# A change to a kernel

A Trainium2 kernel in raw Bass. Each change is traced through the code before it is run; then its result is given, and at the end why.

## The inputs

From the reference program:

~~~python
kernel_name = 'mk_prb_d1_jaxref_r4_4b6281'
~~~

The reference program's inputs, by name, type and shape:

~~~text
L0_attn_hidden_states: float32 [1, 2048, 512]
L0_attn_in_proj_w: float32 [2048, 512]
L0_attn_conv_w: float32 [1024, 4]
L0_attn_conv_b: float32 [1024]
L0_attn_x_proj_w: float32 [64, 1024]
L0_attn_dt_proj_w: float32 [1024, 32]
L0_attn_dt_proj_b: float32 [1024]
L0_attn_A: float32 [1024, 16]
L0_attn_D: float32 [1024]
L0_attn_out_proj_w: float32 [512, 1024]
L0_ffn_gate_w: float32 [64, 512]
L0_ffn_w_gate: float32 [64, 512, 352]
L0_ffn_w_up: float32 [64, 512, 352]
L0_ffn_w_down: float32 [64, 352, 512]
L0_ffn_sw_gate: float32 [512, 704]
L0_ffn_sw_up: float32 [512, 704]
L0_ffn_sw_down: float32 [704, 512]
~~~

## The kernel

This version passes the check below. Parts that the changes do not touch are left out, as marked.

~~~python
from contextlib import ExitStack
import concourse.bass as bass
from concourse import mybir
F32 = mybir.dt.float32
I32 = mybir.dt.int32
U32 = mybir.dt.uint32
F32R = mybir.dt.float32r
ALU = mybir.AluOpType
ACT = mybir.ActivationFunctionType
AX = mybir.AxisListType.X
P = 128
T, H = 2048, 512
KH = H // P
CH = 512
NCH = T // CH
TJ = CH // P
DI, NS, RANK, TAPS = 1024, 16, 32, 4
ND = DI // P
STEPS = NCH * ND
E, TOPK, CAP, I = 64, 6, 64, 352
NP = E // 2
# ... lines 22 to 25 left out
XS = H + E
ROWS = T + CAP
GS = 2
NG = NS // GS
EPS = 1e-5
HD = P // 2
NB = 4
DB = P // NB
NM = NS // NB
JD = 4
# ... lines 36 to 41 left out
def stage1(nc, io, keep):
    with ExitStack() as ctx:
        def sb(name, shape, dt=F32):
            return ctx.enter_context(nc.sbuf_tensor(name, shape, dt))
        def ps(name, shape):
            return ctx.enter_context(nc.psum_tensor(name, shape, F32))
        def sem(name):
            return ctx.enter_context(nc.semaphore(name))
        ssm, ident, gidx, sidx = keep["ssm"], keep["ident"], keep["gidx"], keep["sidx"]
        x, win, tile_in = keep["diag"], keep["C"], keep["tile_in"]
# ... lines 52 to 104 left out
        s_xT, s_xnT = sem("xT_in_psum"), sem("xnT_ready")
# ... lines 106 to 113 left out
        s_zps, s_sz, s_szs = sem("gate_in_psum"), sem("silu_gate_ready"), [sem(f"silu_gate_stored{b}") for b in range(2)]
# ... lines 115 to 125 left out
        xn_v = io["xn_d"][0:T, :].rearrange("(c j p) h -> c p j h", p=P, j=TJ)
        block = ctx.enter_context(nc.Block())
        @block.sync
        def _(sp):
# ... lines 130 to 143 left out
            sp.dma_start(io["xn_d"][T:ROWS, :], zero[0:CAP, :]).then_inc(s_zd, 16)
            def clear_sums(n):
                rows = slice(n * P, (n + 1) * P)
                sp.dma_start(io["moe_a"][rows, :], zero[:, 0:H]).then_inc(s_zd, 16)
                sp.dma_start(io["moe_b"][rows, :], zero[:, 0:H]).then_inc(s_zd, 16)
            def store_gates(c, tiles):
                for d in tiles:
                    sp.wait_ge(s_sz, ND * c + d + 1)
                    sp.dma_start(io["sz_d"][ND * c + d], sz[:, d % 2, :]).then_inc(s_szs[d % 2], 16)
            for c in range(NCH):
# ... lines 154 to 157 left out
                if c == NCH - 1:
                    tile_in.load_gate(sp, 0)
                store_gates(c, range(ND // 2))
                if c == NCH - 1:
                    sp.wait_ge(s_val, NCH)
                    tile_in.load_up(sp, 0)
# ... lines 164 to 168 left out
                sp.dma_start(io["xt_d"][0:STEPS].rearrange("(c d) p t -> c p d t", d=ND)[c], xt[:, :, :]).then_inc(s_xts, 16)
                sp.wait_ge(s_ssm, c + 1)
                for h in range(2):
                    own = slice(c * CH + h * CH // 2, c * CH + (h + 1) * CH // 2)
                    sp.dma_start(io["ts_d"][c][:, h * CH // 2:(h + 1) * CH // 2], ssm[E * h:E * h + RANK, :]).then_inc(s_bcs, 16)
                    sp.dma_start(io["bc_d"][:, own], ssm[E * h + RANK:E * h + E, :]).then_inc(s_bcs, 16)
# ... lines 175 to 178 left out
                    for n in range((NCH - 1) * PER_CHUNK, T // P):
                        clear_sums(n)
                if c == NCH - 2:
                    sp.dma_start(keep["A"][:, :, :], io["A"]).then_inc(keep["s_par"], 16)
# ... lines 183 to 190 stand in the diff
            sp.wait_ge(s_xns, 16 * NCH)
            sp.wait_ge(s_xts, 16 * NCH)
            sp.wait_ge(s_xTs, 16 * NCH)
            sp.wait_ge(s_bcs, 64 * NCH)
        @block.gpsimd
        def _(pool):
            pool.memset(zero[:, :], 0.0).then_inc(s_z, 1)
            pool.memset(ident[:, :], 0.0).then_inc(s_ident, 1)
            pool.memset(mhalf[:, :], -0.5).then_inc(s_const, 1)
            pool.wait_ge(s_ident, 1)
            pool.affine_select(out=ident[:, :], in_=ident[:, :], compare_op=ALU.not_equal, fill=1.0, base=0,
# ... lines 202 to 211 left out
            def w_lo(c, n):
                half, d = order[n]
                tile = d if half == "x" else ND + d
# ... lines 215 to 219 left out
            def first_diagonals(k):
                pool.wait_ge(s_bt, 1)
                pool.wait_ge(s_xn, 2 * TJ)
                pool.tensor_tensor(diag[:, k, :].rearrange("p (a r) -> p a r", a=ND), sel[:, :].unsqueeze(1).to_broadcast([P, ND, HD]),
                                   BT[:, k * ND:k * ND + ND].unsqueeze(2).to_broadcast([P, ND, HD]), ALU.mult).then_inc(keep["s_diag"], 1)
            rstds(0)
            pool.tensor_tensor(sel[:, :], ident[:, 0:P // 2], ident[:, P // 2:P], ALU.add).then_inc(keep["s_sel"], 1)
            pool.wait_ge(keep["s_sel"], 2)
            pool.tensor_tensor(sel4[:, :], sel[:, 0:DB], sel[:, DB:HD], ALU.add).then_inc(keep["s_sel"], 1)
# ... lines 229 to 238 left out
        def _(dve):
# ... lines 240 to 260 left out
            def ln_norm(c):
# ... lines 262 to 264 left out
                for j in range(TJ):
                    dve.tensor_scalar(xs[:, j, 0:H], x[:, c * TJ + j, :],
                                      mv[:, j, 0:1], rstd[:, j:j + 1], ALU.subtract, ALU.mult).then_inc(s_xn, 1)
# ... lines 268 to 281 left out
            def scores(c):
# ... lines 283 to 287 left out
                dve.tensor_tensor(xs[:, :, H:XS], ex[:, :, :], rs[:, :].unsqueeze(2).to_broadcast([P, TJ, E]), ALU.mult).then_inc(s_sc, 1)
# ... lines 289 to 296 left out
            def ranks(c):
# ... lines 298 to 305 left out
                dve.tensor_tensor(val[:, :, :], chosen[:, :, :],
                                  tio[:, c * TJ:c * TJ + TJ].unsqueeze(2).to_broadcast([P, TJ, E]), ALU.mult).then_inc(s_val, 1)
# ... lines 308 to 360 left out
            dve.tensor_copy(lid2[:, 0:CAP], lidx[0:NP, :]).then_inc(s_lid, 1)
            dve.tensor_copy(lid2[:, CAP:2 * CAP], lidx[NP:E, :]).then_inc(s_lid, 1)
            dve.wait_ge(s_lps2, 1)
            dve.tensor_copy(gidx[:, 0:NP], pL_gather).then_inc(s_idx, 1)
            dve.tensor_copy(gidx[:, NP:], pL_gather[:, 0:1]).then_inc(s_idx, 1)
# ... lines 366 to 369 left out
        def _(act):
            act.wait_ge(s_w, 64)
            def w_hi(c, n):
# ... lines 373 to 375 left out
                half, d = order[n]
# ... lines 377 to 379 left out
                act.activation(wp[0][:, n % 2, :], win[:, tile, :], ACT.Copy).then_inc(s_whi, 1)
            def take_xT(c):
                act.wait_ge(s_xT, c + 1)
                if c > 0:
                    act.wait_ge(s_xTs, 16 * c)
                act.activation(xnT[:, :, :], pT[:, :, :], ACT.Copy).then_inc(s_xnT, 1)
                act.activation(xp[0][:, c % 2, :, :], pT[:, :, :], ACT.Copy).then_inc(s_xhi, 1)
            def first_tap(c, d):
# ... lines 388 to 390 left out
                act.activation(xt[:, d, :], pIn[bank["x", d]][:, :], ACT.Identity, bias=cb[:, d:d + 1],
                               scale=cw[:, d, TAPS - 1:TAPS]).then_inc(s_acc, 1)
# ... lines 393 to 395 left out
            def silu_gate(c, d):
# ... lines 397 to 400 left out
                act.activation(sz[:, d % 2, :], pIn[bank["gate", d]][:, :], ACT.Silu).then_inc(s_sz, 1)
            def take_V(c):
# ... lines 403 to 405 left out
                act.activation(V[:, CAP:], pV, ACT.Copy).then_inc(s_V, 1)
            def take_BT(c):
                act.wait_ge(s_btps, c + 1)
                act.activation(BT[:, c * BTC:c * BTC + BTC].rearrange("p (j n) -> p j n", j=JD),
                               pT[:, 0, 0:JD * E].rearrange("p (j e) -> p j e", j=JD)[:, :, RANK:RANK + NS], ACT.Copy).then_inc(s_bt, 1)
# ... lines 411 to 413 left out
            for c in range(NCH):
                act.wait_ge(s_conv, ND * c + ND)
                act.activation(xr[:, :, 0:TAPS - 1], xr[:, :, CH:CH + TAPS - 1], ACT.Copy).then_inc(s_halo, 1)
# ... lines 417 to 421 left out
                act.activation(lT[:, :], pL[:, 0:CH // 2], ACT.Copy).then_inc(s_lT, 1)
# ... lines 423 to 458 left out
                act.activation(ssm[:, :], pL[:, 0:CH // 2], ACT.Copy).then_inc(s_ssm, 1)
            take_BT(NCH - 1)
        @block.tensor
        def _(pe):
            pe.wait_ge(s_ident, 2)
            def turn_x(c):
# ... lines 465 to 472 left out
                ins.then_inc(s_xT, 1)
            def token_halves(c, w, src, kinds, s_each, s_done):
                for k in range(kinds):
                    if s_each is not None:
                        pe.wait_ge(s_each, kinds * c + (k + 1))
                    for h in range(2):
                        ins = pe.matmul(pL[E * h:E * h + E, 0:CH // 2], w[:, k, :], src[:, k, h * CH // 2:(h + 1) * CH // 2],
                                        start=k == 0, stop=k == kinds - 1, skip_group_check=True)
                ins.then_inc(s_done, 1)
            def in_proj(c, n):
                half, d = order[n]
                if 2 * ND * c + n >= 2:
                    was, e = order[n - 2]
                    pe.wait_ge(s_sz if was == "gate" else s_acc, ND * (c if n >= 2 else c - 1) + (e + 1))
                pe.wait_ge(s_wlo, 2 * ND * c + (n + 1))
                parts = [(p, q, k) for p, q in ((1, 0), (0, 1), (0, 0)) for k in range(KH)]
# ... lines 489 to 491 left out
                ins.then_inc(s_in if half == "x" else s_zps, 1)
            def turn_BC(c):
# ... lines 494 to 496 left out
                for j in range(JD):
                    for h in range(2):
                        r = slice(E * h, E * h + E)
                        ins = pe.matmul(pT[r, 0, j * E:j * E + E], ssm[r, j * HD:j * HD + HD], ident[r, r],
                                        start=True, stop=True)
                ins.then_inc(s_btps, 1)
            def turn_logits(c):
# ... lines 504 to 506 left out
                for j in range(TJ):
                    r = slice(E * (j // 2), E * (j // 2) + E)
                    ins = pe.transpose(lg[:, j, :], lT[r, (j % 2) * P:(j % 2 + 1) * P], ident[r, r])
# ... lines 510 to 512 left out
            def turn_ranks(c):
                pe.wait_ge(s_val, c + 1)
                for j in range(TJ):
                    ins = pe.transpose(pV[:, j * P:(j + 1) * P], val[:, j, :], ident[:, :])
# ... lines 517 to 519 left out
            for c in range(NCH):
# ... lines 521 to 525 left out
                token_halves(c, wgate, xnT, KH, None, s_lps)
# ... lines 527 to 540 left out
            pe.wait_ge(s_sz, ND * NCH)
            pe.wait_ge(s_lid, 2)
            pe.transpose(pL_gather, lid2[:, :], ident[0:NP, 0:NP])
            pe.transpose(pL_scatter, lidx[:, :], ident[0:E, 0:E]).then_inc(s_lps2, 1)
def stage2(nc, io, keep):
    with ExitStack() as ctx:
        def sb(name, shape, dt=F32):
            return ctx.enter_context(nc.sbuf_tensor(name, shape, dt))
        def ps(name, shape):
            return ctx.enter_context(nc.psum_tensor(name, shape, F32))
        def sem(name):
            return ctx.enter_context(nc.semaphore(name))
# ... lines 553 to 577 stand in the diff
        hT = sb("expert_h_T", [P, len(IK), P])
        wsc = sb("score_of_slot", [P, STEPS + 2])
        gi = sb("gather_rows", [P, 2], I32)
        pB = ps("p_dBx", [P, 2, GS * CH])
        pY = ps("p_y", [P, CH])
# ... lines 583 to 595 stand in the diff
        s_xTps, s_xT, s_gps, s_ups, s_sg, s_hh, s_hTps, s_hT, s_yps, s_yo = (
            sem("tokensT_in_psum"), sem("tokensT_ready"),
# ... lines 598 to 604 stand in the diff
        def _(sp):
            sp.sem_inc(s_gst, 32)
            sp.sem_inc(s_sz, 16)
            def load_wd(i):
                for m, (at, k) in enumerate(IK):
                    sp.dma_start(wd[0:k, :, m, :], io["w_down"][i][:, at:at + k, :].rearrange("a p h -> p a h")).then_inc(s_wd, 16)
            def spread_dt(n):
                sp.wait_ge(s_dt, n + 1)
                for b in range(NB):
# ... lines 614 to 629 stand in the diff
                else:
                    sp.dma_start(wg[:, :, :, :].rearrange("p a k i -> p (a k i)"), io["sw_gate"]).then_inc(keep["s_w3"], 16)
                sp.wait_ge(s_hc, NG * ND * c + 5)
                if c + 1 < NCH:
                    load_C(sp, c + 1, d)
                elif d < 1:
                    load_xT(sp, d)
                sp.wait_ge(s_dA, NG * i + 1)
                spread_dt(i + 1)
                sp.wait_ge(s_g, i + 1)
                sp.dma_start(sz[:, :], io["sz_d"][i]).then_inc(s_sz, 16)
                sp.dma_start(io["g_d"][i], gb[:, 1 - i % 2, :]).then_inc(s_gst, 16)
                sp.wait_ge(s_ups, i + 2)
                if i + 1 < STEPS:
                    tile_in.load_up(sp, i + 1)
                else:
# ... lines 646 to 652 stand in the diff
                load_wd(i + 1)
            sp.wait_ge(s_g, STEPS + 1)
            sp.dma_start(io["g_d"][STEPS], gb[:, 1, :]).then_inc(s_gst, 16)
            sp.wait_ge(s_dtr, 16 * NB * (NB - 1) * (STEPS + 1))
        @block.gpsimd
        def _(pool):
            pool.memset(yo[:, :, :], 0.0).then_inc(s_yz, 1)
            for t in (hh[:, :], wsc[:, :], sz[:, :], hc[0], hc[1]):
                pool.memset(t, 0.0).then_inc(s_c0, 1)
            pool.iota(si[:, :, :], [[0, 2], [0, 2]], base=T, channel_multiplier=1).then_inc(s_si, 1)
            pool.wait_ge(s_yz, 1)
            for half in range(2):
                own = slice(half * CAP // 2, (half + 1) * CAP // 2)
                pool.dma_start(io["moe_a"][T:ROWS, :][own, :], yo[own, 0, :]).then_inc(s_sa, 16)
                pool.dma_start(io["moe_b"][T:ROWS, :][own, :], yo[own, 0, :]).then_inc(s_sb, 16)
            def gather(n, u):
# ... lines 669 to 676 stand in the diff
                pool.wait_ge(s_sb, 16 * n + 32)
                if not last:
                    for a in range(2):
                        at = n + NP * a
                        col = sidx[:, at:at + 1] if isinstance(n, int) else sidx[:, bass.ds(at, 1)]
                        pool.tensor_copy(si[:, 1 - u, a:a + 1], col).then_inc(s_si, 1)
                pool.wait_ge(s_si, 2 * n + (1 if last else 3))
                pool.sem_inc(s_past, 1)
                for a, (acc, s_s) in enumerate(((io["moe_a"], s_sa), (io["moe_b"], s_sb))):
                    pool.indirect_dma_start(acc, bass.IndirectOffsetOnAxis(ap=si[:, u, a:a + 1].bitcast(U32), axis=0),
                                            yo[CAP * a:CAP * a + CAP, u, :], None, compute_op=ALU.add).then_inc(s_s, 16)
            gather(0, 0)
            with pool.Fori(0, NCH // 2) as cc:
                for cp in range(2):
                    c = 2 * cc + cp
                    with pool.Fori(0, ND // 2) as j:
                        for u in range(2):
                            i = ND * c + (2 * j + u)
                            pool.wait_ge(s_C, 32 * ND * c + 32 * ND)
                            for g in range(NG):
                                m, b, q = g // NB, g % NB, g % NBUF
                                pool.wait_ge(s_sum, 2 * i + (m + 1))
                                pool.wait_ge(s_scan, NG * i + (g + 5))
                                pool.tensor_tensor(hc[m][:, b, :, :], hb[:, q, :, :],
                                                   Cb[:, NM * cp + GS * m:NM * cp + GS * m + GS, :], ALU.mult).then_inc(s_hc, 1)
                                if g == GATHER_AT:
                                    pool.wait_ge(s_xT, i + 1)
# ... lines 704 to 709 left out
        def _(dve):
            dve.sem_inc(s_scan, 4)
            for t in (carry[:, :, :], hb[:, :, :, CH - 1], pY[:, :], pG[:, :]):
                dve.memset(t, 0.0).then_inc(s_c0, 1)
            dve.wait_ge(s_par, 48)
            def next_dt(n):
                dve.wait_ge(s_zl, n + 1)
                dve.tensor_tensor(dts[:, :], pM[:, :], zl[:, :], ALU.add).then_inc(s_dt, 1)
            def next_dtx(n, u):
                dve.wait_ge(s_xa, 16 * n + 16)
# ... lines 720 to 726 stand in the diff
                dve.wait_ge(s_sum, 2 * n + 2)
                dve.tensor_tensor(gb[:, u, :], pY[:, :], sz[:, :], ALU.mult).then_inc(s_g, 1)
            next_dt(0)
            next_dtx(0, 0)
            dve.wait_ge(s_c0, CLEARED)
            dve.sem_inc(s_hc, 4)
            dve.sem_inc(s_hh, 1)
            with dve.Fori(0, NCH) as c:
                with dve.Fori(0, ND // 2) as j:
                    for u in range(2):
                        i = ND * c + (2 * j + u)
                        for g in range(NG):
# ... lines 739 to 745 stand in the diff
                                    hb[:, g % NBUF, s, :], dA[:, g % NBUF, s, :],
                                    pB[:, g % 2, :].rearrange("p (t s) -> p s t", s=GS)[:, s, :],
                                    carry[:, bass.ds(i, 1), n:n + 1].rearrange("p a b -> p (a b)"), ALU.mult, ALU.add)
                            ins.then_inc(s_scan, 1)
# ... lines 750 to 754 left out
                            if g == HH_AT:
                                dve.wait_ge(s_sg, i + 1)
                                dve.wait_ge(s_hTps, i + 1)
                                dve.tensor_tensor(hh[:, :], sg[:, :], pG[:, 0:I], ALU.mult).then_inc(s_hg, 1)
                            if g == HH_AT + 1:
                                dve.wait_ge(s_ups, i + 2)
                                dve.wait_ge(s_hg, i + 1)
                                dve.tensor_tensor(hh[:, :], hh[:, :], pU[:, 0:I], ALU.mult).then_inc(s_hh, 1)
            gate(STEPS, 1)
        @block.scalar
        def _(act):
            act.preload_act_table_set("natural_log_exp_and_others")
            act.wait_ge(s_par, 48)
            def softplus_parts(n, d):
                act.wait_ge(s_dtps, n + 1)
                b = dtb[:, d:d + 1] if isinstance(d, int) else dtb[:, bass.ds(d, 1)]
                act.activation(zl[:, :], pM[:, :], ACT.Abs, bias=b).then_inc(s_za, 1)
                act.wait_ge(s_za, n + 1)
                act.sem_inc(s_past, 1)
                act.activation(pM[:, :], pM[:, :], ACT.Relu, bias=b).then_inc(s_zr, 1)
                act.activation(zl[:, :], zl[:, :], ACT.Exp, scale=-1.0).then_inc(s_ze, 1)
# ... lines 776 to 779 left out
            def dt_blocks(n, u, used):
                act.wait_ge(s_dt, n + 1)
                if used is not None:
                    act.wait_ge(s_dA, used)
                for b in range(NB):
# ... lines 785 to 795 stand in the diff
                act.wait_ge(s_sa, 16 * n + 16)
                act.wait_ge(s_sb, 16 * n + 16)
                act.activation(yo[:, u, :], pG[:, :], ACT.Copy, scale=col).then_inc(s_yo, 1)
            def take_hT(n):
                act.wait_ge(s_hTps, n + 1)
# ... lines 801 to 809 stand in the diff
            def steps(c, cp, j):
                    for u in range(2):
                        i = ND * c + (2 * j + u)
                        d = 2 * j + u
                        act.wait_ge(s_dtc, i + 1)
                        act.wait_ge(s_dtr, 16 * NB * (NB - 1) * i + 16 * NB * (NB - 1))
                        for g in range(NG):
                            q, b = g % NBUF, g % NB
                            row, at = (i + (ND - 1), g + NG - NBUF) if g < NBUF else (i + ND, g - NBUF)
                            act.wait_ge(s_scan, NG * i + (g + 1))
                            act.activation(carry[:, bass.ds(row, 1), GS * at:GS * at + GS].rearrange("p a b -> p (a b)"),
                                           hb[:, q, :, CH - 1], ACT.Copy).then_inc(s_cry, 1)
                            for s in range(GS):
# ... lines 823 to 834 stand in the diff
                                softplus_log(i + 1)
                            if g == SILU_AT:
                                act.wait_ge(s_gps, i + 2)
                                act.activation(sg[:, :], pG[:, 0:I], ACT.Exp, scale=-1.0).then_inc(s_se, 1)
                            if g == SILU_AT + 1:
                                take_hT(i)
                                act.wait_ge(s_se, 2 * i + 1)
                                act.activation(sg[:, :], sg[:, :], ACT.Ln, bias=1.0).then_inc(s_se, 1)
                                act.wait_ge(s_se, 2 * i + 2)
                                act.activation(sg[:, :], sg[:, :], ACT.Exp, scale=-1.0).then_inc(s_sg, 1)
# ... lines 845 to 858 stand in the diff
                        steps(2 * cc + cp, cp, j)
            weight_outputs(STEPS, 0)
            take_hT(STEPS)
            weight_outputs(STEPS + 1, 1)
        @block.tensor
        def _(pe):
# ... lines 865 to 878 stand in the diff
            def dtx_T(n):
                pe.wait_ge(s_dtx, n + 1)
                for j in range(JD):
                    ins = pe.transpose(pM[:, j * P:(j + 1) * P], dtx[:, j * P:(j + 1) * P], ident[:, :])
                ins.then_inc(s_dxTps, 1)
            def gate_or_up(pX, w, ks, s_done):
                for k in ks:
                    for a in range(2):
                        r = slice(CAP * a, CAP * a + CAP)
                        ins = pe.matmul(pX[r, 0:I], xgT[:, k, r], w[:, a, k, :], start=k == 0, stop=k == KH - 1)
                if KH - 1 in ks:
                    ins.then_inc(s_done, 1)
            def transpose_h(n):
                pe.wait_ge(s_hh, n + 1)
                for m, (at, k) in enumerate(IK):
                    ins = pe.transpose(pU[0:k, m * P:(m + 1) * P], hh[:, at:at + k], ident[:, :])
                ins.then_inc(s_hTps, 1)
            def down(n):
                pe.wait_ge(s_hT, n + 1)
                pe.wait_ge(s_wd, 16 * len(IK) * (n + 1))
                for m, (at, k) in enumerate(IK):
                    for a in range(2):
# ... lines 901 to 907 stand in the diff
                out = pB[:, g % 2, :].rearrange("p (i j r s) -> p i j s r", i=2, j=JD, s=GS)
                for j in range(JD):
                    for half in range(2):
# ... lines 911 to 926 stand in the diff
                    for b in range(NB):
# ... lines 928 to 972 stand in the diff
            down(STEPS)
def stage3(nc, io, keep):
    with ExitStack() as ctx:
        def sb(name, shape, dt=F32):
            return ctx.enter_context(nc.sbuf_tensor(name, shape, dt))
        def ps(name, shape):
            return ctx.enter_context(nc.psum_tensor(name, shape, F32))
        def sem(name):
            return ctx.enter_context(nc.semaphore(name))
        xT = keep["C"]
        swg, swu = (w[:, :, :, :].rearrange("p a k i -> p (a k i)").rearrange("p (k i) -> p k i", i=ISH)
                    for w in (keep["tile_in"].wg, keep["tile_in"].wu))
        swd_rows = sb("sw_down_rows", [P, TJ, H])
        swd = [swd_rows[:, m, :] for m in range(TJ)] + [keep["diag"][:, ND + NI + m, :] for m in range(NI - TJ)]
        wo = sb("w_out", [P, ND, H])
        gc = keep["diag"][:, 0:ND, :]
        wp = [sb(f"sw_parts_{n}", [P, 2, 2, KH, P], F32R) for n in ("hi", "lo")]
        xhi, xlo = sb("xT_hi", [P, KH, CH], F32R), sb("xT_lo", [P, KH, CH], F32R)
        xc = keep["C"]
        ma, mb = sb("moe_part_a", [P, TJ, H]), sb("moe_part_b", [P, TJ, H])
# ... lines 993 to 995 left out
        pG = [ps(f"p_shared_g{b}", [P, CH]) for b in range(2)]
        pU = [ps(f"p_shared_u{b}", [P, CH]) for b in range(2)]
        pO = [ps(f"p_out{b}", [P, H]) for b in range(TJ)]
# ... lines 999 to 1014 left out
        block = ctx.enter_context(nc.Block())
        @block.sync
        def _(sp):
# ... lines 1018 to 1025 left out
            for b in range(2):
                sp.sem_inc(s_st[b], 16)
            with sp.Fori(0, NCH) as c:
# ... lines 1029 to 1033 left out
                sp.dma_start(xc[:, bass.ds(TJ * c, TJ), :], x_v[c]).then_inc(s_xc, 16)
# ... lines 1035 to 1042 left out
        def _(pool):
            pool.sem_inc(s_base, 1)
            def residuals(c):
# ... lines 1046 to 1048 left out
                own = slice(TJ * c, TJ * c + TJ) if isinstance(c, int) else bass.ds(TJ * c, TJ)
                pool.tensor_tensor(xc[:, own, :], xc[:, own, :], ma[:, :, :], ALU.add).then_inc(s_base, 1)
            with pool.Fori(0, NCH - 1) as c:
                residuals(c)
                pool.wait_ge(s_xhi, c + 2)
                pool.tensor_tensor(xlo[:, :, :], xT[:, bass.ds(KH * c + KH, KH), :], xhi[:, :, :], ALU.subtract).then_inc(s_xlo, 1)
            residuals(NCH - 1)
        @block.vector
        def _(dve):
            dve.sem_inc(s_res, 1)
            dve.sem_inc(s_hs, 2)
            dve.wait_ge(s_xhi, 1)
            dve.tensor_tensor(xlo[:, :, :], xT[:, 0:KH, :], xhi[:, :, :], ALU.subtract).then_inc(s_xlo, 1)
# ... lines 1062 to 1073 left out
            with dve.Fori(0, NCH) as c:
                for m, n in enumerate(rows):
                    dve.wait_ge(s_sg, NI * c + (m + 1))
                    dve.tensor_tensor(hs[0:n, m, :], sg[0:n, m % 2, :], pU[m % 2][0:n, :], ALU.mult).then_inc(s_hs, 1)
# ... lines 1078 to 1083 left out
                for j in range(TJ):
# ... lines 1085 to 1089 left out
                    dve.tensor_tensor(res[:, j % 2, :], xc[:, bass.ds(TJ * c + j, 1), :].rearrange("p a h -> p (a h)"), pO[j][:, :], ALU.add).then_inc(s_res, 1)
        @block.scalar
        def _(act):
            def x_hi(c):
                own = slice(0, KH) if isinstance(c, int) else bass.ds(KH * c, KH)
                if not isinstance(c, int):
                    act.wait_ge(keep["s_xT3"], 16 * NCH)
                act.activation(xhi[:, :, :], xT[:, own, :], ACT.Copy).then_inc(s_xhi, 1)
# ... lines 1098 to 1100 left out
            def w_hi(m):
                for a, w in enumerate((swg, swu)):
                    act.activation(wp[0][:, m % 2, a, :, 0:rows[m]], w[:, :, m * P:m * P + rows[m]], ACT.Copy).then_inc(s_whi, 1)
            w_hi(0)
            w_hi(1)
            def silus(c):
                for m, n in enumerate(rows):
                    act.wait_ge(s_gu, NI * c + (m + 1))
                    act.wait_ge(s_hs, NI * c + (m + 1))
                    act.activation(sg[0:n, m % 2, :], pG[m % 2][0:n, :], ACT.Silu).then_inc(s_sg, 1)
# ... lines 1111 to 1113 left out
            def k_hi(c, k):
# ... lines 1115 to 1119 left out
                for a, src in enumerate(tiles[k][:2]):
                    act.activation(kp[0][0:tiles[k][2], k % 2, a, :], src, ACT.Copy).then_inc(s_khi, 1)
# ... lines 1122 to 1124 left out
            with act.Fori(0, NCH - 1) as c:
# ... lines 1126 to 1134 left out
        def _(pe):
            pe.sem_inc(s_kused, 2)
            with pe.Fori(0, NCH) as c:
                pe.wait_ge(s_xlo, c + 1)
                pe.sem_inc(s_past, 1)
                for m, n in enumerate(rows):
                    pe.wait_ge(s_wlo, 2 * NI * c + (2 * m + 2))
                    pe.wait_ge(s_hs, NI * c + (m + 1))
                    pe.sem_inc(s_past, 1)
                    for pX, a in ((pG, 0), (pU, 1)):
                        parts = [(w, x, k) for w, x in ((1, xhi), (0, xlo), (0, xhi)) for k in range(KH)]
# ... lines 1146 to 1150 left out
                for k in range(NK):
                    pe.wait_ge(s_klo, 2 * NK * c + (2 * k + 2))
                    pe.sem_inc(s_past, 1)
# ... lines 1154 to 1158 left out
                        if k == NK - 1 and j < TJ - 1:
                            ins.then_inc(s_o, 1)
                    ins.then_inc(s_kused, 1)
class TileInputs:
# ... lines 1163 to 1188 stand in the diff
        sem = lambda name: ctx.enter_context(nc.semaphore(name))
        keep = {
            "ident": sb("identity", [P, P]),
            "sel": sb("half_identity", [P, HD]),
            "sel4": sb("sum_over_states", [P, DB]),
            "BT": sb("B_by_token", [P, (NCH + 1) * BTC]),
            "gidx": sb("gather_lists", [P, NP + 1], I32),
# ... lines 1196 to 1201 left out
            "tile_in": TileInputs(nc, io, ctx),
            "s_sel": sem("sum_weights_set"),
            "s_par": sem("params_loaded"),
            "s_diag": sem("diagonals_ready"),
# ... lines 1206 to 1212 left out
        def load_C(sp, c, a):
            m, own = a // 2, slice(c * CH, c * CH + CH)
            for p in (2 * (a % 2), 2 * (a % 2) + 1):
                row = NS + NM * p + m
                sp.dma_start(keep["C"][p * DB:p * DB + DB, NM * (c % 2) + m, :], io["bc_d"][row:row + 1, own].to_broadcast([DB, CH])).then_inc(keep["s_C"], 16)
        def load_xT(sp, c):
            sp.dma_start(keep["C"][:, KH * c:KH * c + KH, :], io["xnT_d"][c]).then_inc(keep["s_xT3"], 16)
        keep.update(load_C=load_C, load_xT=load_xT)
        with ExitStack() as first:
            keep["ssm"] = first.enter_context(nc.sbuf_tensor("x_proj_out", [2 * E, CH // 2], F32))
            stage1(nc, io, keep)
        keep.update({
            "gated": sb("y_gated", [P, 2, CH]),
            "expert_y": sb("expert_y", [P, 2, H]),
# ... lines 1227 to 1230 left out
def kernel(**inputs):
# ... lines 1232 to 1237 left out
    wdt = np.ascontiguousarray(v["dt_proj_w"].T.reshape(RANK, ND, P).transpose(1, 0, 2))
    col = lambda a: np.ascontiguousarray(a.reshape(ND, P).T)
    dtb = col(v["dt_proj_b"])
    pairs = lambda a: np.stack([a[:NP], a[NP:]], axis=1)
    xpw = v["x_proj_w"]
    by_residue = [xpw[:RANK]] + [xpw[RANK + at + p:RANK + at + NS:NB] for at in (0, NS) for p in range(NB)]
    arrays = {
        "x": v["hidden_states"].reshape(T, H),
        "w_in": tiled(wi.T).reshape(P, KH, 2 * ND, P).transpose(0, 2, 1, 3).reshape(P, 2 * ND, KH * P),
# ... lines 1247 to 1249 left out
        "w_dt": wdt,
        "dt_b": np.concatenate([dtb, dtb[:, :1]], axis=1),
        "A": v["A"].reshape(ND, NB, DB, NM // GS, GS, NB).transpose(5, 2, 0, 3, 1, 4).reshape(P, ND, NS),
        "D": np.concatenate([col(v["D"])] * 2, axis=1),
# ... lines 1254 to 1261 left out
    io = {k: nc.dram_tensor(f"in_{k}", a.shape, F32, kind="ExternalInput").ap() for k, a in arrays.items()}
# ... lines 1263 to 1265 left out
        io[name] = nc.dram_tensor(name, shape, F32, kind="Internal").ap()
# ... lines 1267 to 1270 left out
~~~

## The check

Each version is built for the chip and then run in the instruction-level simulator with its race detector on. The run must end, and the outputs must be finite and agree with the reference within bounds. A version can fail by a data race, a semaphore race, a deadlock, NaN or inf, wrong values, a read of memory that it has not written, or a refusal by the build. The simulator fills memory that was never written with NaN and refuses most reads of bytes that still belong to an earlier tile.

## Change 1, to the kernel above

~~~diff
--- before.py
+++ after.py
@@ -183,8 +183,8 @@
                     sp.dma_start(keep["D"][:, :], io["D"]).then_inc(keep["s_par"], 16)
                     sp.dma_start(keep["dt_b"][:, :], io["dt_b"]).then_inc(keep["s_par"], 16)
                     tile_in.load_dt(sp, 0)
-                    tile_in.load_xa(sp, 0, tile_in.xa)
-                    tile_in.load_dt(sp, 1)
+                    tile_in.load_xa(sp, 0)
+                    tile_in.load_xa(sp, 1)
             for b in range(2):
                 sp.wait_ge(s_szs[b], 16 * STEPS // 2)
             sp.wait_ge(s_zd, 16 * (1 + 2 * T // P))
@@ -553,25 +553,24 @@
         ident, sel, sel4, gidx, sidx = keep["ident"], keep["sel"], keep["sel4"], keep["gidx"], keep["sidx"]
         diag, Cb, A, Dp, dtb = keep["diag"], keep["C"], keep["A"], keep["D"], keep["dt_b"]
         tile_in, BT, load_C, load_xT = keep["tile_in"], keep["BT"], keep["load_C"], keep["load_xT"]
-        wdt, ts = tile_in.wdt, tile_in.ts
+        wdt, ts, xa = tile_in.wdt, tile_in.ts, tile_in.xa
         s_par, s_xa, s_wdt, s_diag, s_C = keep["s_par"], tile_in.s_xa, tile_in.s_wdt, keep["s_diag"], keep["s_C"]
         wg, wu, s_wg, s_wu = tile_in.wg, tile_in.wu, tile_in.s_wg, tile_in.s_wu
         gb, yo, si = (keep[n] for n in ("gated", "expert_y", "scatter_rows"))
         s_gst, s_sa, s_sb = keep["s_gst"], keep["s_sa"], keep["s_sb"]
         wd = sb("w_down_pair", [P, 2, len(IK), H])
         sz = sb("silu_gate_tile", [P, CH])
-        xa = [tile_in.xa, sb("xt_odd_tiles", [P, CH])]
-        Dd = sb("D_diagonal", [P, 2, P])
+        xD = sb("x_times_D", [P, CH])
         zl = sb("dt_ln", [P, CH])
         dts = sb("dt_rows", [P, CH])
         dtr = sb("dt_blocks", [P, 2, NB, CH])
         dtx = sb("dt_x", [P, CH])
-        dtxT = sb("dt_x_T", [P, 2, JD * P])
+        dtxT = sb("dt_x_T", [P, JD * P])
         dA = sb("dA", [P, NBUF, GS, CH])
         hb = sb("state", [P, NBUF, GS, CH])
         hc = [sb("h_times_C", [P, NB, GS, CH])[:, :, :, :], Cb[:, ND:, :].rearrange("p (b s) t -> p b s t", s=GS)]
         carry = sb("state_carry", [P, ND + STEPS, NS])
-        xg = sb("tokens_of_pair", [P, 2, XS])
+        xg = sb("tokens_of_pair", [P, XS])
         xgT = sb("tokens_T", [P, KH, P])
         sg = sb("sigmoid_g", [P, I])
         hh = sb("expert_h", [P, I])
@@ -583,13 +582,13 @@
         pG, pU = ps("p_g", [P, CH]), ps("p_u", [P, CH])
         pM = ps("p_dt", [P, CH])
         s_wd = sem("w_down_loaded")
-        s_xg = [sem(f"tokens_gathered{u}") for u in range(2)]
+        s_xg = sem("tokens_gathered")
         s_yz = sem("zero_rows_set")
         s_gi, s_si = sem("gather_rows_set"), sem("scatter_rows_set")
         s_dtps, s_za, s_zr, s_ze, s_zl, s_dt, s_dtc, s_dtr = (
             sem("dt_in_psum"), sem("dt_abs_ready"), sem("dt_relu_ready"), sem("dt_exp_ready"), sem("dt_ln_ready"),
             sem("dt_ready"), sem("dt_copied"), sem("dt_blocks_loaded"))
-        s_dtx, s_dxTps, s_dxT = sem("dtx_ready"), sem("dtxT_in_psum"), sem("dtxT_ready")
+        s_dtx, s_dxTps, s_dxT = sem("dtx_ready"), sem("dtxT_in_psum"), [sem(f"dtxT_ready{h}") for h in range(2)]
         s_bps, s_dA, s_scan, s_hc, s_sum, s_cry = (sem("dBx_in_psum"), sem("dA_ready"), sem("scan_done"), sem("hc_ready"),
                                                    sem("hc_summed"), sem("carry_saved"))
         s_se, s_hg = sem("sigmoid_parts"), sem("silu_g_ready")
@@ -598,7 +597,7 @@
             sem("expert_g_in_psum"), sem("expert_u_in_psum"), sem("sigmoid_g_ready"), sem("h_ready"), sem("hT_in_psum"), sem("hT_ready"),
             sem("expert_y_in_psum"), sem("expert_y_ready"))
         s_past = sem("wait_passed2")
-        s_sz, s_Dd, s_g, s_c0 = sem("silu_gate_loaded"), sem("D_diagonal_ready"), sem("gated_ready"), sem("buffers_cleared")
+        s_sz, s_xD, s_g, s_c0 = sem("silu_gate_loaded"), sem("x_times_D_ready"), sem("gated_ready"), sem("buffers_cleared")
         CLEARED = 9
         block = ctx.enter_context(nc.Block())
         @block.sync
@@ -614,16 +613,15 @@
                     for p in range(NB):
                         if p != b:
                             sp.dma_start(dtr[DB * p:DB * p + DB, n % 2, b, :], dts[DB * b:DB * b + DB, :]).then_inc(s_dtr, 16)
+            sp.wait_ge(s_dtps, 1)
+            tile_in.load_dt(sp, 1)
             spread_dt(0)
             load_wd(0)
-            tile_in.load_xa(sp, 1, xa[1])
             for i in range(STEPS):
                 c, d = i // ND, i % ND
-                sp.wait_ge(s_dtps, i + 1)
+                sp.wait_ge(s_dtps, i + 2)
                 if i + 2 < STEPS:
                     tile_in.load_dt(sp, i + 2)
-                else:
-                    sp.sem_inc(s_wdt[i % 2], 32)
                 sp.wait_ge(s_gps, i + 2)
                 if i + 1 < STEPS:
                     tile_in.load_gate(sp, i + 1)
@@ -646,7 +644,7 @@
                     sp.dma_start(wu[:, :, :, :].rearrange("p a k i -> p (a k i)"), io["sw_up"]).then_inc(keep["s_w3"], 16)
                 sp.wait_ge(s_sum, 2 * i + 3)
                 if i + 2 < STEPS:
-                    tile_in.load_xa(sp, i + 2, xa[i % 2])
+                    tile_in.load_xa(sp, i + 2)
                 else:
                     sp.sem_inc(s_xa, 16)
                 sp.wait_ge(s_yps, i + 2)
@@ -669,8 +667,8 @@
                 pool.tensor_copy(gi[:, u:u + 1], gidx[:, n:n + 1] if isinstance(n, int) else gidx[:, bass.ds(n, 1)]).then_inc(s_gi, 1)
                 pool.wait_ge(s_gi, n + 1)
                 pool.sem_inc(s_past, 1)
-                pool.indirect_dma_start(xg[:, u, :], None, io["xn_d"],
-                                        bass.IndirectOffsetOnAxis(ap=gi[:, u:u + 1].bitcast(U32), axis=0)).then_inc(s_xg[u], 16)
+                pool.indirect_dma_start(xg[:, :], None, io["xn_d"],
+                                        bass.IndirectOffsetOnAxis(ap=gi[:, u:u + 1].bitcast(U32), axis=0)).then_inc(s_xg, 16)
             def scatter(n, u, last=False):
                 pool.wait_ge(s_yo, n + 1)
                 pool.wait_ge(s_sa, 16 * n + 32)
@@ -720,7 +718,7 @@
                 dve.wait_ge(s_dt, n + 1)
                 by_row = "p (i j r) -> p i j r"
                 dve.tensor_tensor(dtx[:, :].rearrange("p (j i r) -> p i j r", i=2, j=JD), dts[:, :].rearrange(by_row, i=2, j=JD),
-                                  xa[u][:, :].rearrange(by_row, i=2, j=JD), ALU.mult).then_inc(s_dtx, 1)
+                                  xa[:, u, :].rearrange(by_row, i=2, j=JD), ALU.mult).then_inc(s_dtx, 1)
             def gate(n, u):
                 dve.wait_ge(s_gst, 16 * n + 16)
                 dve.wait_ge(s_sz, 16 * n + 16)
@@ -739,7 +737,7 @@
                             dve.wait_ge(s_hc, NG * i + (g + 1))
                             dve.wait_ge(s_cry, NG * i + (g + 1))
                             dve.wait_ge(s_dA, NG * i + (g + 1))
-                            dve.wait_ge(s_bps, NG * i + (g + 1))
+                            dve.wait_ge(s_bps, NG * i + (g + 2))
                             for s in range(GS):
                                 n = GS * g + s
                                 ins = dve.tensor_tensor_scan(
@@ -785,11 +783,15 @@
                     own = slice(DB * b, DB * b + DB)
                     ins = act.activation(dtr[own, u, b, :], dts[own, :], ACT.Copy)
                 ins.then_inc(s_dtc, 1)
-            def D_diagonal(u, d):
-                act.activation(Dd[:, u, :], ident[:, :], ACT.Copy, scale=d).then_inc(s_Dd, 1)
-            def take_dtxT(n, u):
+            def x_times_D(u, d):
+                act.activation(xD[:, :], xa[:, u, :], ACT.Copy, scale=d).then_inc(s_xD, 1)
+            def take_dtxT(n, part, used):
                 act.wait_ge(s_dxTps, n + 1)
-                act.activation(dtxT[:, u, :], pM[:, :], ACT.Copy).then_inc(s_dxT, 1)
+                if used is not None:
+                    act.wait_ge(s_bps, used)
+                own = slice(part * HD, part * HD + HD)
+                act.activation(dtxT[:, :].rearrange("p (j d) -> p j d", j=JD)[:, :, own],
+                               pM[:, :].rearrange("p (j d) -> p j d", j=JD)[:, :, own], ACT.Copy).then_inc(s_dxT[part], 1)
             def weight_outputs(n, u):
                 col = wsc[:, n:n + 1] if isinstance(n, int) else wsc[:, bass.ds(n, 1)]
                 act.wait_ge(s_yps, n + 1)
@@ -801,9 +803,8 @@
                 act.activation(hT[:, :, :].rearrange("p m s -> p (m s)"), pU[:, 0:len(IK) * P], ACT.Copy).then_inc(s_hT, 1)
             softplus_parts(0, 0)
             softplus_log(0)
-            D_diagonal(0, Dp[:, 0:1])
+            take_dtxT(0, 0, None)
             dt_blocks(0, 0, None)
-            take_dtxT(0, 0)
             act.wait_ge(s_c0, CLEARED)
             act.wait_ge(s_sa, 32)
             act.wait_ge(s_sb, 32)
@@ -823,12 +824,18 @@
                                 ins = act.activation(dA[:, q, s, :], dtr[:, u, b, :], ACT.Exp,
                                                      scale=A[:, bass.ds(d, 1), GS * g + s:GS * g + s + 1].rearrange("p a b -> p (a b)"))
                             ins.then_inc(s_dA, 1)
+                            if g == 0:
+                                act.wait_ge(s_sum, 2 * i + 1)
+                                act.wait_ge(s_xa, 16 * i + 16)
+                                x_times_D(u, Dp[:, bass.ds(d, 1)])
+                            if g == 1:
+                                take_dtxT(i, 1, NG * i + 1)
                             if g == WEIGHT_AT:
                                 weight_outputs(i, u)
                                 act.wait_ge(s_xTps, i + 1)
                                 for a in range(2):
                                     r = slice(CAP * a, CAP * a + CAP)
-                                    act.activation(wsc[r, bass.ds(i + 2, 1)], xg[r, u, bass.ds(i + (H + NP * a), 1)], ACT.Copy)
+                                    act.activation(wsc[r, bass.ds(i + 2, 1)], xg[r, bass.ds(i + (H + NP * a), 1)], ACT.Copy)
                                 act.activation(xgT[:, :, :].rearrange("p k s -> p (k s)"), pU[:, :], ACT.Copy).then_inc(s_xT, 1)
                             if g == SOFTPLUS_AT:
                                 softplus_parts(i + 1, d + 1)
@@ -845,14 +852,12 @@
                             if g == DT_COPY_AT:
                                 dt_blocks(i + 1, 1 - u, NG * i + 1)
                             if g == NG - 1:
-                                take_dtxT(i + 1, 1 - u)
+                                take_dtxT(i + 1, 0, NG * i + 7)
                                 for a in range(ND):
                                     ins = act.activation(
                                         diag[:, bass.ds(d + ND * (1 - cp), 1), a * HD:a * HD + HD].rearrange("p x r -> p (x r)"), sel[:, :],
                                         ACT.Copy, scale=BT[:, bass.ds(BTC * c + (BTC + ND * d + a), 1)])
                                 ins.then_inc(s_diag, 1)
-                                act.wait_ge(s_sum, 2 * i + 1)
-                                D_diagonal(1 - u, Dp[:, bass.ds(d + 1, 1)])
             with act.Fori(0, NCH // 2) as cc:
                 for cp in range(2):
                     with act.Fori(0, ND // 2) as j:
@@ -865,14 +870,14 @@
             for s_free in (s_gps, s_ups, s_yps):
                 pe.sem_inc(s_free, 1)
             pe.sem_inc(s_sum, 1)
+            pe.sem_inc(s_bps, 1)
             pe.wait_ge(keep["s_sel"], 3)
-            def dt_proj(n, u, half):
-                pe.wait_ge(s_wdt[u], 32 * half)
-                r = slice(RANK * u, RANK * u + RANK)
-                pe.matmul(pM[:, :], wdt[r, :], ts[r, :], start=True, stop=True).then_inc(s_dtps, 1)
-            def tokens_T(n, u, half):
-                pe.wait_ge(s_xg[u], 16 * half)
-                xgk = xg[:, u, 0:H].rearrange("s (p k) -> s k p", k=KH)
+            def dt_proj(n):
+                pe.wait_ge(s_wdt, 32 * n + 32)
+                pe.matmul(pM[:, :], wdt[:, :], ts[:, :], start=True, stop=True).then_inc(s_dtps, 1)
+            def tokens_T(n):
+                pe.wait_ge(s_xg, 16 * n + 16)
+                xgk = xg[:, 0:H].rearrange("s (p k) -> s k p", k=KH)
                 for k in range(KH):
                     ins = pe.transpose(pU[:, k * P:(k + 1) * P], xgk[:, k, :], ident[:, :])
                 ins.then_inc(s_xTps, 1)
@@ -901,7 +906,7 @@
                         r = slice(CAP * a, CAP * a + CAP)
                         ins = pe.matmul(pG[r, :], hT[0:k, m, r], wd[0:k, a, m, :], start=m == 0, stop=m == len(IK) - 1)
                 ins.then_inc(s_yps, 1)
-            def dBx(i, cp, u, g):
+            def dBx(i, cp, g):
                 pe.wait_ge(s_scan, NG * i + (g + 3))
                 pe.sem_inc(s_past, 1)
                 m, b = g // NB, g % NB
@@ -911,16 +916,16 @@
                         k = slice(HD * half, HD * half + HD)
                         for p in range(NB):
                             at = (p % 2 * NM + GS * m) * HD
-                            ins = pe.matmul(out[DB * p:DB * p + DB, half, j, :, :], dtxT[k, u, j * P + DB * b:j * P + DB * b + DB],
+                            ins = pe.matmul(out[DB * p:DB * p + DB, half, j, :, :], dtxT[k, j * P + DB * b:j * P + DB * b + DB],
                                             diag[k, ND * cp + 2 * j + p // 2, at:at + GS * HD].rearrange("k (s r) -> k s r", s=GS),
                                             start=True, stop=True)
                 ins.then_inc(s_bps, 1)
-            def skip(i, u):
+            def skip(i):
                 pe.wait_ge(s_g, i + 1)
-                pe.wait_ge(s_Dd, i + 1)
+                pe.wait_ge(s_xD, i + 1)
                 for b in range(NB):
                     own = slice(DB * b, DB * b + DB)
-                    pe.matmul(pY[own, :], Dd[:, u, own], xa[u][:, :], start=True, stop=False, skip_group_check=True)
+                    pe.matmul(pY[own, :], ident[:, own], xD[:, :], start=True, stop=False, skip_group_check=True)
             def sum_states(i, m, steps_ago):
                 pe.wait_ge(s_hc, NG * i + (NB * m + 8 - NG * steps_ago))
                 for s in range(GS):
@@ -928,45 +933,44 @@
                         ins = pe.matmul(pY[DB * b:DB * b + DB, :], sel4[:, :], hc[m][:, b, s, :],
                                         start=False, stop=m == 1 and s == GS - 1, skip_group_check=True)
                 ins.then_inc(s_sum, 1)
-            dt_proj(0, 0, 1)
+            dt_proj(0)
             dtx_T(0)
-            tokens_T(0, 0, 1)
+            tokens_T(0)
             pe.wait_ge(s_c0, CLEARED)
             with pe.Fori(0, NCH // 2) as cc:
                 for cp in range(2):
                     c = 2 * cc + cp
-                    with pe.Fori(0, ND // 2) as j:
-                        for u in range(2):
-                            i = ND * c + (2 * j + u)
-                            half = ND // 2 * c + (j + 1)
-                            pe.wait_ge(s_diag, ND * c + ND)
-                            pe.wait_ge(s_dxT, i + 1)
-                            dBx(i, cp, u, 0)
-                            dt_proj(i + 1, 1 - u, half + u)
-                            dBx(i, cp, u, 1)
-                            pe.wait_ge(s_xT, i + 1)
-                            pe.wait_ge(s_yo, i + 1)
-                            pe.wait_ge(s_wg, 16 * i + 16)
-                            gate_or_up(pG, wg, range(KH), s_gps)
-                            dBx(i, cp, u, 2)
-                            sum_states(i, 1, 1)
-                            transpose_h(i)
-                            dBx(i, cp, u, 3)
-                            pe.wait_ge(s_hT, i + 1)
-                            pe.wait_ge(s_wu, 16 * i + 16)
-                            gate_or_up(pU, wu, range(KH // 2), s_ups)
-                            dBx(i, cp, u, 4)
-                            gate_or_up(pU, wu, range(KH // 2, KH), s_ups)
-                            dBx(i, cp, u, 5)
-                            dtx_T(i + 1)
-                            dBx(i, cp, u, 6)
-                            skip(i, u)
-                            sum_states(i, 0, 0)
-                            dBx(i, cp, u, 7)
-                            pe.wait_ge(s_hg, i + 1)
-                            down(i)
-                            pe.wait_ge(s_hh, i + 2)
-                            tokens_T(i + 1, 1 - u, half + u)
+                    with pe.Fori(0, ND) as d:
+                        i = ND * c + d
+                        pe.wait_ge(s_diag, ND * c + ND)
+                        pe.wait_ge(s_dxT[0], i + 1)
+                        dBx(i, cp, 0)
+                        pe.wait_ge(s_dxT[1], i + 1)
+                        dt_proj(i + 1)
+                        dBx(i, cp, 1)
+                        pe.wait_ge(s_xT, i + 1)
+                        pe.wait_ge(s_yo, i + 1)
+                        pe.wait_ge(s_wg, 16 * i + 16)
+                        gate_or_up(pG, wg, range(KH), s_gps)
+                        dBx(i, cp, 2)
+                        sum_states(i, 1, 1)
+                        transpose_h(i)
+                        dBx(i, cp, 3)
+                        pe.wait_ge(s_hT, i + 1)
+                        pe.wait_ge(s_wu, 16 * i + 16)
+                        gate_or_up(pU, wu, range(KH // 2), s_ups)
+                        dBx(i, cp, 4)
+                        gate_or_up(pU, wu, range(KH // 2, KH), s_ups)
+                        dBx(i, cp, 5)
+                        dtx_T(i + 1)
+                        dBx(i, cp, 6)
+                        skip(i)
+                        sum_states(i, 0, 0)
+                        dBx(i, cp, 7)
+                        pe.wait_ge(s_hg, i + 1)
+                        down(i)
+                        pe.wait_ge(s_hh, i + 2)
+                        tokens_T(i + 1)
             sum_states(STEPS, 1, 1)
             transpose_h(STEPS)
             pe.wait_ge(s_yo, STEPS + 1)
@@ -1163,26 +1167,24 @@
     def __init__(self, nc, io, ctx):
         sb = lambda name, shape: ctx.enter_context(nc.sbuf_tensor(name, shape, F32))
         self.io = io
-        self.wdt = sb("w_dt", [2 * RANK, P])
-        self.ts = sb("ts_tile", [2 * RANK, CH])
-        self.xa = sb("xt_for_dtx", [P, CH])
+        self.wdt = sb("w_dt", [RANK, P])
+        self.ts = sb("ts_tile", [RANK, CH])
+        self.xa = sb("xt_for_dtx", [P, 2, CH])
         self.wg = sb("w_gate_pair", [P, 2, KH, I])
         self.wu = sb("w_up_pair", [P, 2, KH, I])
         self.s_wg = ctx.enter_context(nc.semaphore("w_gate_loaded"))
         self.s_wu = ctx.enter_context(nc.semaphore("w_up_loaded"))
         self.s_xa = ctx.enter_context(nc.semaphore("xt_for_dtx_loaded"))
-        self.s_wdt = [ctx.enter_context(nc.semaphore(f"dt_operands_loaded{u}")) for u in range(2)]
-    def load_xa(self, sp, i, xa):
-        sp.dma_start(xa[:, :], self.io["xt_d"][i]).then_inc(self.s_xa, 16)
+        self.s_wdt = ctx.enter_context(nc.semaphore("dt_operands_loaded"))
+    def load_xa(self, sp, i):
+        sp.dma_start(self.xa[:, i % 2, :], self.io["xt_d"][i]).then_inc(self.s_xa, 16)
     def load_gate(self, sp, i):
         sp.dma_start(self.wg[:, :, :, :], self.io["w_gate"].rearrange("n a (p k) i -> n p a k i", k=KH)[i]).then_inc(self.s_wg, 16)
     def load_up(self, sp, i):
         sp.dma_start(self.wu[:, :, :, :], self.io["w_up"].rearrange("n a (p k) i -> n p a k i", k=KH)[i]).then_inc(self.s_wu, 16)
     def load_dt(self, sp, i):
-        u = i % 2
-        r = slice(RANK * u, RANK * u + RANK)
-        sp.dma_start(self.wdt[r, :], self.io["w_dt"][i % ND]).then_inc(self.s_wdt[u], 16)
-        sp.dma_start(self.ts[r, :], self.io["ts_d"][i // ND]).then_inc(self.s_wdt[u], 16)
+        sp.dma_start(self.wdt[:, :], self.io["w_dt"][i % ND]).then_inc(self.s_wdt, 16)
+        sp.dma_start(self.ts[:, :], self.io["ts_d"][i // ND]).then_inc(self.s_wdt, 16)
 def layer_kernel(nc, io):
     with ExitStack() as ctx:
         sb = lambda name, shape, dt=F32: ctx.enter_context(nc.sbuf_tensor(name, shape, dt))
~~~

### Trace

1. The diff, hunk by hunk.
 - Stage 1 SP: `load_xa` now runs for tiles 0 and 1, and `load_dt(sp, 1)` leaves.
 - Stage 2 buffers: `xa` is `tile_in.xa`. `Dd` becomes `xD` [P,CH]. `dtxT` and `xg` lose their second slot.
 - Semaphores: `s_xg` becomes one, `s_dxT` becomes two, and `s_Dd` becomes `s_xD`.
 - Stage 2 SP: `load_dt(sp, 1)` comes after `wait_ge(s_dtps, 1)`. The loop waits `s_dtps` i+2, and the `else: sp.sem_inc(s_wdt[i % 2], 32)` is removed.
 - Pool: the gather writes `xg[:, :]` and increments `s_xg`.
 - DVE: it reads `xa[:, u, :]`, and the `s_bps` threshold rises by one.
 - ACT: `x_times_D` at g 0, and `take_dtxT` split into column halves (g 1 and g 7).
 - PE: `s_bps` is seeded with 1, `dt_proj(n)` waits `32 * n + 32`, `tokens_T(n)` waits `16 * n + 16`, `skip` uses `ident` and `xD`, and the loop runs over `d`.
 - TileInputs: `wdt` and `ts` have 32 partitions, `xa` has two slots, and `s_wdt` is one semaphore.

2. Do two `load_xa` in flight confuse `s_xa`? DVE waits 16 for tile 0 while tile 1 may also add 16. In the old code, SP issued `load_xa(sp, 1, ...)` after `s_dt` >= 1, and `next_dt(0)` does not wait on `s_xa`, so the two loads had no more order within stage 2. If the end of a block drains DMAs, both loads are now complete before stage 2. If it does not, the exposure is the old one. The Trainium skill on DMA warns that two DMAs sharing a semaphore can fill each other's count, so a small risk remains. In the steady state, `load_xa(i+2)` follows `s_sum` 2i+3. That is `sum_states(i,0,0)`, after `dtx_T(i+1)`, which needed `s_dtx` i+2 and so `s_xa` 16(i+2). Ordered.

3. Is an `xa` slot free at `load_xa(i+2)`? Its readers are `next_dtx(i)` and `x_times_D` in step i. `skip(i)` waits `s_xD` i+1 and precedes the sum that SP waits for. Both reads are finished.

4. Is `xD` overwritten early? ACT waits `s_sum` 2i+1. The seed is 1 and each step adds 2, so at i=0 the value 1 is there. At i=1 the value 3 means `sum_states(0,0,0)` is done, and at i=31 the value is 63. `skip(i-1)` comes before that sum in PE order, and matmuls complete in program order. Could this wait hang ACT at g 0? The PE work up to that sum uses ACT results of step i-1 or earlier only. The scan threshold in `dBx(i-1,6)`, 8(i-1)+9 = 8i+1, equals what ACT has already waited for at g 0 of step i. It closes.

5. Dimensions of `skip`: `ident[:, own]` is K=128 by 32 columns, and `xD[:, :]` is [128,512]. The output is 32 partitions of one bank. Row d of `xD` goes to row d of `pY`, so the product is D times x, as before. `Dp[:, bass.ds(d, 1)]` is a [P,1] scale on ScalarE, legal in the form already used.

6. `s_bps` with seed 1: after `dBx(i,g)` it is 8i+g+2, and DVE waits exactly that. At i=0, g=0 it is 2.

7. Is `dtxT` with one slot safe? `dBx` reads columns 32b of each 128 block, with b = g % 4. Columns 0-63 serve g 0, 1, 4, 5, and columns 64-127 serve g 2, 3, 6, 7. Part 0 for i+1 waits 8i+7, which is `dBx(i,5)` done. Part 1 for i waits 8i+1, which is `dBx(i-1,7)` done. PE waits `s_dxT[0]` before g 0 and `s_dxT[1]` before g 2. Both halves close.

8. Is `pM` held long enough for part 1? `dtx_T(i)` leaves it there. PE stops at `pe.wait_ge(s_dxT[1], i + 1)` before `dt_proj(i + 1)` overwrites it. ACT reaches g 1 with `s_bps` 8i+1 and scans from groups already fed, so there is no cycle. The new wait protects the bank.

9. `xg` with one slot: `gather(i+1)` is behind `pool.wait_ge(s_xT, i + 1)`, whose increment comes after the two `wsc` copies and the `xgT` copy on ACT (strict FIFO by the Trainium skill's tensor engine page). `tokens_T(i)` was over before `s_xTps`. The gather call stands in left-out lines 704-709. One gather is in flight at a time, so `16 * n + 16` is unambiguous.

10. `s_wdt`: is each count reachable? STEPS = NCH * ND = 4 * 8 = 32. `dt_proj(0)` waits 32, from `load_dt(0)` in stage 1. SP then waits `s_dtps` 1 and loads tile 1, giving 64. In the loop, i=0 waits `s_dtps` 2, which `dt_proj(1)` provides after `s_wdt` 64, and `load_dt(2)` gives 96. A middle trip, i=15: `dt_proj(16)` waits 544. Loads 0..16 are 17 times 32 = 544, good. The single buffer is reloaded only after its matmul has completed.

11. The last trips. i=29: SP loads tile 31, the 32nd load, so `s_wdt` = 1024. i=30: PE's `dt_proj(31)` waits 32 * 31 + 32 = 1024 and passes. SP waits `s_dtps` 32, 32 < 32 is false, and nothing is issued. i=31: PE runs `dt_proj(32)` and waits 32 * 32 + 32 = 1056. Who adds the last 32? The old code had `sp.sem_inc(s_wdt[i % 2], 32)`: at i=30 it took `s_wdt[0]` from 512 to 544, and the old last call waited 32 * 17 = 544. So that increment was needed, and it is gone. The stage 2 SP program is printed in full and holds no other `s_wdt` increment. By contrast, `s_xa` keeps its `else` increment, and `next_dtx(32)` needs 528.

12. Consequence: PE stops after `dBx(31,0)`. SP at i=31 stops at `sp.wait_ge(s_dtps, 33)`. ACT stops at `softplus_parts(32, ...)` for the same count, or before it for PE work. DVE lacks `dBx(31,1)`. No engine can add the missing 32, so the stop holds on every schedule.

13. Weighing: the one-slot buffers and the split transposes close by their waits. The shared `s_xa` at the start is only a possible complaint and is equivalent to the older ordering. The missing final increment of `s_wdt` (1024 against 1056) is certain. The forecast is a hang at the last step of stage 2.

Verdict before the run: it deadlocks (chance of passing: 3 in 100).

### Result

The version deadlocked.

~~~text
DeadlockException: Deadlock detected!
simulate(): machine quiescent with 10 timeline(s) still parked — deadlock:
  The program has branches, so an instruction said to be still to come may never run.
  Core 0: PE is stuck at I-6829 (Matmult, kernel.py:877): dt_operands_loaded (Sem103) is 1024 and must be >= 1056. Everything found on this core that adds to it has run; SP I-3600 (DMACopy, kernel.py:1187) is the last in program order.
  Core 0: PL is stuck at I-4071 (TensorTensor, kernel.py:698): scan_done (Sem181) is 253 and must be >= 254. DVE I-4210 (TensorScalarPtr, kernel.py:743) adds 1 on each pass of its loop, and DVE is stuck in that loop at I-8366; 15 more instructions would add to it.
  Core 0: ACT is stuck at I-8530 (FusedRegOps, just before kernel.py:769): dt_in_psum (Sem167) is 32 and must be >= 33. PE I-6430 (Matmult, kernel.py:877) adds 1 on each pass of its loop, and PE is stuck in that loop at I-6829; 1 more instruction would add to it.
  Core 0: SP is stuck at I-3659 (EventSemaphore, just before kernel.py:629): dt_in_psum (Sem167) is 32 and must be >= 33. PE I-6430 (Matmult, kernel.py:877) adds 1 on each pass of its loop, and PE is stuck in that loop at I-6829; 1 more instruction would add to it.
  Core 0: DVE is stuck at I-8366 (FusedRegOps, just before kernel.py:743): dBx_in_psum (Sem179) is 250 and must be >= 251. PE I-6423 (Matmult, kernel.py:919) adds 1 on each pass of its loop, and PE is stuck in that loop
~~~

## Trying a fix

Step 11 found this fault: PE's line, `dt_operands_loaded` 1024 against 1056, is its `dt_proj(32)` wait. ACT and SP lack that matmul's `dt_in_psum` 33. A repair must supply 32 once, at SP's i=30, where the removed `else` stood.

~~~diff
--- before.py
+++ after.py
@@ -623,4 +623,6 @@
                 if i + 2 < STEPS:
                     tile_in.load_dt(sp, i + 2)
+                elif i + 1 < STEPS:
+                    sp.sem_inc(s_wdt, 32)
                 sp.wait_ge(s_gps, i + 2)
                 if i + 1 < STEPS:
~~~

At i=30 SP has passed `s_dtps` 32, so `dt_proj(31)` has already counted its 1024 and the added 32 is ordered after that wait. The count becomes 1056, `dt_proj(32)` runs, and its increment releases SP and ACT. The other final counts, such as 528 on `s_xa`, are reachable. The remaining risk is step 2's pair of `load_xa` DMAs sharing `s_xa`, or wrong values that the hang hid; neither is as likely as a pass. Chance of passing: 82 in 100.

The patched version passed the check.

The run confirms the count: with 32 added once at i = 30, `dt_proj(32)` passes and all three stages end with agreeing outputs; the patched version was not run on a chip. The patch cures the fault. It gives up no part of the change, because it only supplies the final count on the merged semaphore. The 32 did not have to be given only once: a plain `else` there would add 32 again at i = 31, after `dt_proj(32)` has passed, where no wait remains to count it. The feared race on `s_xa` was not reported. The printed code shows no second place that needs the same repair.

## Why change 1 failed

The rule comes from the code: a pipeline that calls `dt_proj(i + 1)` in every step makes one call more than there are loads, and the surplus call's wait has to be met by some further increment, here one that moves no data. Before the change, the `else` branch supplied it. The surplus call may reread tile 31's operands, since no real step uses its result.

A chip would stop at the same wait (not run): the program holds an unsatisfiable wait, which the Trainium skill on debugging hangs lists as a usual cause of hangs.

The trace in hindsight. The forecast of a deadlock was right. Step 11 decided it, and step 12's stops agree with the message. Step 9 rested partly on the left-out gather call. The failing run ended at the last trip; the patched version's pass shows that the simulator accepts the split `dtxT`, the single `xg` and the two early `load_xa` on one `s_xa`. It does not settle step 2's concern about the shared `s_xa` on a chip.

To carry over. When a pipeline computes one step ahead and its semaphores or their increments are changed, total every increment against the last surplus call's threshold. A removed `else` increment needs a replacement where that total falls short.
